# A change to a kernel

A Trainium2 kernel in Tile for eight cores. Each change is traced through the code before it is run; then its result is given, and at the end why.

## The inputs

From the reference program:

~~~python
kernel_name = 'mk_audio_tower_d1_tok_audfeat1024_r4_b59509'
~~~

The reference program's inputs, by name, type and shape, before any split over the cores:

~~~text
x: bfloat16 [64, 1, 750]
L0_tok_w1: bfloat16 [32, 1, 15]
L0_tok_b1: bfloat16 [32]
L0_tok_w2: bfloat16 [64, 32, 7]
L0_tok_b2: bfloat16 [64]
L0_tok_w3: bfloat16 [256, 64, 9]
L0_tok_b3: bfloat16 [256]
L0_tok_w4: bfloat16 [256, 8, 3]
L0_tok_b4: bfloat16 [256]
L0_tok_w5: bfloat16 [256, 256, 1]
L0_tok_b5: bfloat16 [256]
L0_tok_rope_freqs: bfloat16 [8]
L0_tok_norm_w: bfloat16 [256]
L0_attn_w_qkv: bfloat16 [256, 3072]
L0_attn_w_out: bfloat16 [1024, 256]
L0_attn_b_out: bfloat16 [256]
L0_attn_ln_gamma: bfloat16 [256]
L0_attn_ln_beta: bfloat16 [256]
L0_ffn_Wg: bfloat16 [256, 8]
L0_ffn_W1: bfloat16 [8, 256, 512]
L0_ffn_W2: bfloat16 [8, 512, 256]
~~~

## The kernel

This version passes the check below.

~~~python
import numpy as np
import ml_dtypes
import concourse.bass as bass
import concourse.tile as tile
from concourse import mybir
BF = mybir.dt.bfloat16
F32 = mybir.dt.float32
ACT = mybir.ActivationFunctionType
ALU = mybir.AluOpType
AX = mybir.AxisListType
CORES = ("core_a", "core_b", "hbm")
def input_shard_spec():
    return {"x": (CORES, None, None)}
def _consts():
    p = np.arange(128)
    gmask = ((p[:, None] % 32) // 8 == np.arange(32)[None, :] // 8).astype(np.float32)
    pswap = np.zeros((128, 128), np.float32)
    pswap[p, p ^ 1] = 1.0
    ma = np.zeros((128, 4, 32), np.float32)
    mb = np.zeros((128, 4, 20), np.float32)
    for b in range(4):
        for r in range(20):
            if r % 4 == b:
                ma[b, :, r] = 1.0
            else:
                mb[b, :, r] = -1.0e9
    oh = np.zeros((128, 8), np.float32)
    oh[p, (p % 16) // 2] = 1.0
    iota = np.tile(np.arange(8, dtype=np.float32), (128, 1))
    sgn = np.where(p % 2 == 0, 1.0, -1.0).astype(np.float32)[:, None]
    cols = [gmask, oh, iota, sgn, sgn], [pswap, ma.reshape(128, 128), mb.reshape(128, 80)]
    return [np.ascontiguousarray(np.concatenate(c, 1)).astype(ml_dtypes.bfloat16) for c in cols]
def kernel(tc, ins, outs):
    ET = mybir.EngineType
    with tc.manual_schedule(engines={ET.SP, ET.Activation, ET.DVE, ET.PE, ET.Pool}):
        _body(tc, ins, outs)
def _body(tc, ins, outs):
    nc = tc.nc
    V, S, G, T = nc.vector, nc.scalar, nc.gpsimd, nc.tensor
    out = outs[0]
    c1_d, c2_d = (nc.inline_tensor(c, name=f"c{i}_d") for i, c in enumerate(_consts()))
    def dap(name, offset, ap):
        return bass.AP(tensor=ins[name][:].tensor, offset=offset, ap=ap)
    def bc(ap, axis, n):
        a = [list(v) for v in ap.ap]
        a.insert(axis, [0, n])
        return bass.AP(tensor=ap.tensor, offset=ap.offset, ap=a)
    def bcol(ap):
        return bass.AP(tensor=ap.tensor, offset=ap.offset, ap=[list(ap.ap[0]), [0, 128]])
    with tc.sbuf_pool(name="sb", bufs=1) as sb:
        pools = []
        def push(name):
            pools.append(tc.psum_pool(name=name, bufs=1))
            pools.append(pools[-1].__enter__())
        def pop():
            pools.pop()
            pools.pop().__exit__(None, None, None)
        def t_(shape, dt, name):
            return sb.tile(shape, dt, name=name)
        def pt(name, dt=F32, bufs=4):
            return pools[-1].tile([128, 512 if dt == F32 else 1024], dt, name=name, tag="p", bufs=bufs)
        def pa(name, dt=F32, pool=1):
            return pools[pool].tile([128, 4, 512 if dt == F32 else 1024], dt, name=name, tag="A", bufs=1)
        def p8(name, dt=F32):
            return pt(name, dt, 8)
        fl = lambda x: x[:].rearrange("p a b -> p (a b)")
        f2 = lambda x: x.rearrange("p m n -> p (m n)")
        frow = t_([128, 8], BF, "frow")
        xs = t_([8, 840], BF, "xs")
        w1p = t_([32, 64], BF, "w1p")
        w2n = t_([64, 32, 7], BF, "w2n")
        w3n = t_([128, 2, 64, 9], BF, "w3n")
        w3r = t_([128, 9, 64], BF, "w3r")
        w3T = [t_([128, 4, 128], BF, f"w3T{m}") for m in range(2)]
        w3l = [t_([128, 128], BF, f"w3l{m}") for m in range(2)]
        w4n = t_([128, 2, 8, 3], BF, "w4n")
        w5n = t_([128, 2, 256], BF, "w5n")
        c1 = t_([128, 50], BF, "c1")
        c2 = t_([128, 336], BF, "c2")
        brow1 = t_([128, 128], BF, "brow1")
        brow2 = t_([128, 128], BF, "brow2")
        brow = t_([128, 1024], BF, "brow")
        nwp = t_([128, 2], BF, "nwp")
        gb = t_([128, 2, 2], BF, "gb")
        wg = t_([128, 2, 8], BF, "wg")
        wout = t_([128, 8, 256], BF, "wout")
        wqk = t_([128, 2, 2048], BF, "wqk")
        wvv = t_([128, 2, 1024], BF, "wvv")
        w1s = t_([128, 8, 2, 512], BF, "w1s")
        w2s = t_([128, 8, 4, 256], BF, "w2s")
        pswap, maskA, maskB = c2[:, 0:128], c2[:, 128:256], c2[:, 256:336]
        gmask, onehot, iota8, sgn = c1[:, 0:32], c1[:, 32:40], c1[0:40, 40:48], c1[:, 48:49]
        It = t_([128, 128], BF, "It")
        I = It[:]
        bmt = t_([128, 200], BF, "bmt")
        bm = bmt[:]
        onesA = t_([128, 128], BF, "onesA")
        onesB = t_([128, 128], BF, "onesB")
        onesN = t_([128, 128], BF, "onesN")
        one1 = t_([128, 32], BF, "one1")
        h2s = t_([128, 30, 8], BF, "h2s")
        h3p = t_([128, 2, 2, 7, 4], BF, "h3p")
        n1T = t_([128, 2, 2, 32], BF, "n1T")
        E = t_([128, 2, 8, 32], BF, "E")
        w2c = t_([128, 256], BF, "w2c")
        browc = t_([128, 256], BF, "browc")
        eps = t_([128, 4], F32, "eps")
        tc_ = t_([128, 2, 5, 8], F32, "tc_")
        S.preload_act_table_set("trig_and_small")
        ld = nc.sync.dma_start
        def vec_ld(q, out_, nm_):
            q(out=out_, in_=dap(nm_, 0, [[1, 128], [128, 2]]))
        def brow_ld(q, i, nm_):
            q(out=brow[0:1, 256 * i:256 + 256 * i], in_=dap(nm_, 0, [[0, 1], [1, 256]]))
        gd = G.dma_start
        gd(out=w2n[:], in_=ins["L0_tok_w2"][:, :, :])
        V.memset(w1p[:], 0.0)
        V.memset(xs[:, 0:32], 0.0)
        V.memset(xs[:, 780:840], 0.0)
        gd(out=w1p[:, 24:39], in_=ins["L0_tok_w1"][:, 0, :])
        ld(out=frow[:], in_=dap("L0_tok_rope_freqs", 0, [[0, 128], [1, 8]]))
        ld(out=xs[:, 31:781], in_=ins["x"][:, 0, :])
        V.memset(It[:], 1.0)
        V.memset(brow1[:], 0.0)
        G.affine_select(out=It[:], in_=It[:], pattern=[[-1, 128]], compare_op=ALU.is_equal, fill=0.0, base=0, channel_multiplier=1)
        V.memset(brow1[32:33, 0:96], -1.0e4)
        V.memset(brow1[64:65, 32:128], -1.0e4)
        V.memset(brow2[:], 0.0)
        gd(out=brow2[0:1, :].rearrange("o (r c) -> o r c", r=2), in_=dap("L0_tok_b2", 0, [[0, 1], [0, 2], [1, 64]]))
        for m in range(2):
            ld(out=w3n[:, m], in_=ins["L0_tok_w3"][128 * m:128 * m + 128, :, :])
        ld(out=brow1[0:1, :].rearrange("o (r c) -> o r c", r=4), in_=dap("L0_tok_b1", 0, [[0, 1], [0, 4], [1, 32]]))
        wq = ins["L0_attn_w_qkv"]
        ld(out=wqk[:, 0, 0:1024], in_=wq[0:128, 0:1024])
        ld(out=c1[:], in_=c1_d[:, :])
        ld(out=w4n[:], in_=ins["L0_tok_w4"][:, :, :].rearrange("(m p) c t -> p m c t", p=128))
        ld(out=wqk[:, 0, 1024:2048], in_=wq[0:128, 1024:2048])
        ld(out=w5n[:], in_=ins["L0_tok_w5"][:, :, 0].rearrange("(m p) c -> p m c", p=128))
        ld(out=c2[:], in_=c2_d[:, :])
        ld(out=wqk[:, 1], in_=wq[128:256, 0:2048])
        V.memset(brow[:], 0.0)
        vec_ld(gd, nwp[:], "L0_tok_norm_w")
        for i, nm_ in enumerate(("L0_tok_b3", "L0_tok_b4", "L0_tok_b5")):
            brow_ld(gd, i, nm_)
        for i, nm_ in enumerate(("L0_attn_ln_gamma", "L0_attn_ln_beta")):
            vec_ld(ld, gb[:, i, :], nm_)
        brow_ld(ld, 3, "L0_attn_b_out")
        ld(out=wg[:], in_=ins["L0_ffn_Wg"][:, :].rearrange("(k p) e -> p k e", p=128))
        ld(out=wout[:], in_=ins["L0_attn_w_out"][:, :].rearrange("(c p) n -> p c n", p=128))
        ld(out=wvv[:], in_=wq[:, 2048:3072].rearrange("(k p) n -> p k n", p=128))
        for i in range(4):
            ld(out=w1s[:, 2 * i:2 * i + 2], in_=ins["L0_ffn_W1"][2 * i:2 * i + 2, :, :].rearrange("e (k p) n -> p e k n", p=128))
        for i, n in ((0, 2), (2, 2), (4, 2), (6, 1), (7, 1)):
            ld(out=w2s[:, i:i + n], in_=ins["L0_ffn_W2"][i:i + n, :, :].rearrange("e (k p) n -> p e k n", p=128))
        for k in range(2):
            for t in range(5):
                V.memset(tc_[:, k, t, :], float(t / (2 * np.pi * (k + 1))))
        zt = t_([128, 80], F32, "zt")
        zr = t_([128, 80], F32, "zr")
        sn = t_([128, 10, 8], F32, "sn")
        V.tensor_tensor(out=zt[:].rearrange("p (a f) -> p a f", f=8), in0=tc_[:].rearrange("p k t f -> p (k t) f"), in1=bc(frow[:], 1, 10), op=ALU.mult)
        V.memset(bm, 0.0)
        V.tensor_scalar(out=zr[:], in0=zt[:], scalar1=12582912.0, scalar2=-12582912.0, op0=ALU.add, op1=ALU.add)
        V.memset(w2c[:], 0.0)
        V.tensor_tensor(out=zr[:], in0=zt[:], in1=zr[:], op=ALU.subtract)
        V.memset(bmt[0:1, :], 1.0)
        V.memset(bmt[32:33, 0:8], 1.0)
        V.memset(bmt[64:65, 192:200], 1.0)
        V.memset(h2s[:], 0.0)
        for m in range(2):
            V.memset(w3l[m][:], 0.0)
        S.activation(out=sn[:].rearrange("p a f -> p (a f)"), in_=zr[:], func=ACT.Sin, scale=6.283185)
        S.preload_act_table_set("gelu_and_others")
        push("ps0")
        w3p = w3n[:].rearrange("p m c t -> p m t c")
        w2p = w2n[:].rearrange("m c t -> m t c")
        w3f = w3r[:].rearrange("p t c -> p (t c)")
        pX = p8("pX", BF)
        for g in range(25):
            T.transpose(pX[0:39, 8 * g:8 * g + 8], xs[:, 32 * g:32 * g + 39], I[0:8, 0:8])
        xT = t_([128, 200], BF, "xT")
        V.memset(xT[:], 0.0)
        w1T = t_([128, 128], BF, "w1T")
        V.memset(w1T[:], 0.0)
        V.tensor_copy(out=xT[0:39, :], in_=pX[0:39, 0:200])
        pW = p8("pW", BF)
        for j in range(4):
            T.transpose(pW[0:39, 32 * j:32 * j + 32], w1p[:, 24 - 8 * j:63 - 8 * j], I[0:32, 0:32])
        V.tensor_copy(out=w1T[0:39, :], in_=pW[0:39, 0:128])
        G.tensor_copy(out=w3r[:], in_=w3p[:, 1])
        pB0 = p8("pB0", BF)
        def t0(a, k):
            T.transpose(pB0[64 * k:64 * k + 64, a * 128:a * 128 + 128], w3p[:, 0, 2 * a + k, :], I)
        p1 = p8("p1")
        pW2_ = p8("pW2_", BF)
        for k in range(7):
            o = 128 if k < 4 else 64
            T.transpose(pW2_[32 * (k % 4):32 * (k % 4) + 32, o:o + 64], w2p[:, k, :], I[0:64, 0:64])
        V.tensor_copy(out=w2c[:, 128:192], in_=pW2_[:, 128:192])
        V.tensor_copy(out=w2c[0:96, 64:128], in_=pW2_[0:96, 64:128])
        T.matmul(p1[:, 0:200], lhsT=brow1[:], rhs=bm, start=True, stop=False)
        T.matmul(p1[:, 0:200], lhsT=w1T[:], rhs=xT[:], start=False, stop=True)
        h1 = t_([128, 25, 8], BF, "h1")
        S.activation(out=fl(h1), in_=p1[:, 0:200], func=ACT.Gelu)
        def w3_out(m, pB, copy):
            copy(out=w3T[m][:].rearrange("p a n -> p (a n)"), in_=pB[:, 0:512])
            copy(out=w3l[m][0:64, :], in_=pB[0:64, 512:640])
        for a in range(4):
            for k in range(2):
                t0(a, k)
        T.transpose(pB0[0:64, 512:640], w3p[:, 0, 8, :], I)
        p2 = p8("p2")
        T.matmul(p2[:, 0:184], lhsT=brow2[:], rhs=bm[:, 0:184], start=True, stop=False)
        for i, o in enumerate((128, 64, 0)):
            T.matmul(p2[:, 0:184], lhsT=w2c[:, o:o + 128], rhs=h1[:, i:i + 23, :].rearrange("p u b -> p (u b)"), start=False, stop=i == 2)
        w3_out(0, pB0, S.copy)
        S.activation(out=h2s[:, 4:27, :].rearrange("p u b -> p (u b)"), in_=p2[:, 0:184], func=ACT.Gelu)
        cf = t_([128, 10, 8], F32, "cf")
        cs = t_([128, 10], F32, "cs")
        cq = t_([128, 5], F32, "cq")
        nwq = t_([128, 2], F32, "nwq")
        nwf = t_([128, 2], F32, "nwf")
        cA = t_([128, 2, 2, 5, 4], BF, "cA")
        sB = t_([128, 2, 2, 5, 4], BF, "sB")
        pB1 = p8("pB1", BF)
        for a in range(4):
            T.transpose(pB1[:, a * 128:a * 128 + 128], w3f[:, 128 * a:128 * a + 128], I)
        T.transpose(pB1[0:64, 512:640], w3f[:, 512:576], I)
        V.memset(h3p[:], 0.0)
        w4b = t_([128, 2, 3, 32], BF, "w4b")
        w4c = t_([128, 6, 32], BF, "w4c")
        w4T = t_([128, 6, 128], BF, "w4T")
        V.memset(w4T[:], 0.0)
        for m in range(2):
            V.tensor_tensor(
                out=w4b[:, m].rearrange("p t (g i) -> p t g i", i=8), in0=bc(w4n[:, m].rearrange("p c t -> p t c"), 2, 4),
                in1=bc(gmask.rearrange("p (g i) -> p g i", i=8), 1, 3), op=ALU.mult)
        V.tensor_tensor(out=cf[:], in0=sn[:], in1=bc(onehot, 1, 10), op=ALU.mult)
        V.transpose(w4c[:].rearrange("p a n -> p (a n)"), w4b[:].rearrange("p m t n -> p (m t n)"))
        for q in range(4):
            V.tensor_copy(out=w4T[32 * q:32 * q + 32, :, 32 * q:32 * q + 32], in_=w4c[32 * q:32 * q + 32, :, :])
        w3_out(1, pB1, V.tensor_copy)
        V.tensor_reduce(out=cs[:], in_=cf[:], axis=AX.X, op=ALU.add)
        w5T = t_([128, 2, 256], BF, "w5T")
        pB3 = p8("pB3", BF)
        for k in range(2):
            for m in range(2):
                T.transpose(pB3[:, k * 256 + m * 128:k * 256 + m * 128 + 128], w5n[:, m, 128 * k:128 * k + 128], I)
        pN = p8("pN")
        T.matmul(pN[:, 0:2], lhsT=pswap, rhs=nwp[:], start=True, stop=True)
        S.copy(out=fl(w5T), in_=pB3[:, 0:512])
        p3 = p8("p3")
        h2v = h2s[:].rearrange("p q (h b) -> p q h b", h=2)
        for m in range(2):
            T.matmul(p3[:, 40 * m:40 * m + 40], lhsT=brow[:, 128 * m:128 + 128 * m], rhs=bm[:, 0:40], start=True, stop=False)
            o = p3[:, 40 * m:40 * m + 40].rearrange("p (h v b) -> p h v b", h=2, v=5)
            for a in range(4):
                r = h2v[:, 2 * a:2 * a + 21:5, :, :].rearrange("p q h b -> p h q b")
                T.matmul(o, lhsT=w3T[m][:, a, :], rhs=r, start=False, stop=False)
            r = h2v[:, 8:29:5, :, :].rearrange("p q h b -> p h q b")
            T.matmul(o, lhsT=w3l[m][:], rhs=r, start=False, stop=True)
        h3f = h3p[:].rearrange("p m h v b -> p m h (v b)")
        S.activation(out=h3f[:, :, :, 4:24], in_=p3[:, 0:80].rearrange("p (m h n) -> p m h n", m=2, h=2), func=ACT.Gelu)
        ex4 = lambda a: bc(bc(a, 2, 4), 1, 2)
        V.scalar_tensor_tensor(out=cq[:], in0=cs[:, 5:10], scalar=-2.0, in1=cs[:, 5:10], op0=ALU.mult, op1=ALU.mult)
        V.tensor_scalar(out=nwf[:], in0=nwp[:], scalar1=1.0, scalar2=None, op0=ALU.mult)
        V.tensor_scalar(out=cq[:], in0=cq[:], scalar1=1.0, scalar2=None, op0=ALU.add)
        V.tensor_scalar(out=nwq[:], in0=pN[:, 0:2], scalar1=sgn, scalar2=None, op0=ALU.mult)
        for m in range(2):
            V.tensor_scalar(out=cA[:, m], in0=ex4(cq[:]), scalar1=nwf[:, m:m + 1], scalar2=None, op0=ALU.mult)
        for m in range(2):
            V.tensor_scalar(out=sB[:, m], in0=ex4(cs[:, 0:5]), scalar1=nwq[:, m:m + 1], scalar2=None, op0=ALU.mult)
        cAf = cA[:].rearrange("p m h t b -> p (m h t b)")
        sBf = sB[:].rearrange("p m h t b -> p (m h t b)")
        G.memset(onesA[:], 1.0 / 256)
        G.memset(onesB[:], 1.0e-5 / 256)
        G.memset(onesN[:], -1.0 / 256)
        for i, v in enumerate((1.0e-13, 1.0e-8, 1.0e-6, 1.0e-5)):
            G.memset(eps[:, i:i + 1], v)
        G.memset(one1[:], 1.0)
        G.memset(browc[:], 0.0)
        p4 = p8("p4")
        for m in range(2):
            o = p4[:, 40 * m:40 * m + 40]
            T.matmul(o, lhsT=brow[:, 256 + 128 * m:384 + 128 * m], rhs=bm[:, 0:40], start=True, stop=False)
            for k in range(3):
                T.matmul(o.rearrange("p (h n) -> p h n", h=2), lhsT=w4T[:, 3 * m + k, :], rhs=h3f[:, m, :, 4 * k:4 * k + 20], start=False, stop=k == 2)
        h4 = t_([128, 2, 40], BF, "h4")
        S.activation(out=fl(h4), in_=p4[:, 0:80], func=ACT.Gelu)
        p5 = p8("p5")
        for m in range(2):
            o = p5[:, 40 * m:40 * m + 40]
            T.matmul(o, lhsT=brow[:, 512 + 128 * m:640 + 128 * m], rhs=bm[:, 0:40], start=True, stop=False)
            for k in range(2):
                T.matmul(o, lhsT=w5T[:, k, 128 * m:128 * m + 128], rhs=h4[:, k, :], start=False, stop=k == 1)
        h5 = t_([128, 2, 40], BF, "h5")
        S.activation(out=f2(h5[:]), in_=p5[:, 0:80], func=ACT.Gelu)
        S.preload_act_table_set("natural_log_exp_and_others")
        pop()
        push("psA")
        push("ps1")
        hA = t_([128, 2, 40], BF, "hA")
        hB = t_([128, 2, 40], BF, "hB")
        sq5 = t_([128, 2, 40], BF, "sq5")
        sqc = t_([128, 2, 40], BF, "sqc")
        cenb = t_([128, 2, 40], BF, "cenb")
        ms = t_([128, 8], F32, "ms")
        wbn = t_([128, 8], BF, "wbn")
        V.tensor_tensor(out=f2(hA[:]), in0=f2(h5[:]), in1=cAf, op=ALU.mult)
        V.tensor_tensor(out=f2(hB[:]), in0=f2(h5[:]), in1=sBf, op=ALU.mult)
        G.tensor_tensor(out=f2(sq5[:]), in0=f2(h5[:]), in1=f2(h5[:]), op=ALU.mult)
        pq = [pt("pq0"), pt("pq1")]
        pH = pt("pH")
        pS2 = pt("pS2")
        pS = pa("pS")[:, 0, :]
        cenp = pH[:, 0:80].rearrange("p (m n) -> p m n", m=2)
        hup = pS2[:, 120:200].rearrange("p (m n) -> p m n", m=2)
        for i, (st, hx) in enumerate(((I, hA), (pswap, hB))):
            T.matmul(cenp, lhsT=st, rhs=hx[:], start=i == 0, stop=False)
            for k in range(2):
                T.matmul(cenp, lhsT=onesN[:], rhs=bc(hx[:, k, :], 1, 2), start=False, stop=i == 1 and k == 1)
        V.memset(n1T[:], 0.0)
        V.memset(E[:].rearrange("p h a n -> p (h a n)"), 0.0)
        V.tensor_copy(out=f2(cenb[:]), in_=pH[:, 0:80])
        V.tensor_tensor(out=f2(sqc[:]), in0=f2(cenb[:]), in1=f2(cenb[:]), op=ALU.mult)
        for m in range(2):
            T.matmul(pS[:, 0:40], lhsT=onesB[:], rhs=sq5[:, m, :], start=m == 0, stop=False)
        def proj(b, cs_):
            for c in cs_:
                for w in range(2):
                    col = 1024 * w + 128 * (4 * b + c)
                    for k in range(2):
                        T.matmul(pq[b][:, (2 * c + w) * 40:(2 * c + w) * 40 + 40], lhsT=wqk[:, k, col:col + 128], rhs=cenb[:, k, :], start=k == 0, stop=k == 1)
        proj(0, range(2))
        for m in range(2):
            T.matmul(pS[:, 0:40], lhsT=onesA[:], rhs=sqc[:, m, :], start=False, stop=m == 1)
        proj(0, range(2, 4))
        proj(1, range(4))
        for m in range(2):
            T.matmul(pS2[:, 40:80], lhsT=onesA[:], rhs=sq5[:, m, :], start=m == 0, stop=m == 1)
        T.matmul(hup, lhsT=I, rhs=hA[:], start=True, stop=False)
        T.matmul(hup, lhsT=pswap, rhs=hB[:], start=False, stop=True)
        for m in range(2):
            T.matmul(pS2[:, 100:101], lhsT=onesA[:], rhs=gb[:, 1, m:m + 1], start=m == 0, stop=m == 1)
        g1 = t_([128, 40], F32, "g1")
        r1 = t_([128, 40], F32, "r1")
        S.activation(out=g1[:], in_=pS[:, 0:40], func=ACT.Ln, bias=eps[:, 0:1])
        S.activation(out=g1[:], in_=g1[:], func=ACT.Exp, scale=-0.5)
        S.activation(out=r1[:], in_=pS2[:, 40:80], func=ACT.Ln, bias=eps[:, 1:2])
        S.activation(out=r1[:], in_=r1[:], func=ACT.Exp, scale=-0.5)
        dg = t_([128, 2, 128], BF, "dg")
        gng = t_([128, 2], BF, "gng")
        mb_ = t_([1, 1], F32, "mb_")
        V.tensor_reduce(out=mb_[:], in_=brow[0:1, 768:1024], axis=AX.X, op=ALU.add)
        for m in range(2):
            V.tensor_scalar(out=dg[:, m, :], in0=I, scalar1=gb[:, 0, m:m + 1], scalar2=None, op0=ALU.mult)
        V.tensor_scalar(out=gng[:], in0=gb[:, 0, :], scalar1=-1.0 / 256, scalar2=None, op0=ALU.mult)
        qk = t_([128, 8, 2, 40], BF, "qk")
        for b in range(2):
            V.tensor_tensor(out=qk[:, 4 * b:4 * b + 4].rearrange("p c w n -> p (c w) n"), in0=pq[b][:, 0:320].rearrange("p (a n) -> p a n", n=40), in1=bc(g1[:], 1, 8), op=ALU.mult)
        V.tensor_scalar(out=mb_[:], in0=mb_[:], scalar1=-1.0 / 256, scalar2=None, op0=ALU.mult)
        S.activation(out=browc[0:1, :], in_=brow[0:1, 768:1024], func=ACT.Identity, bias=mb_[0:1, 0:1])
        V.tensor_tensor(out=n1T[:, :, :, 0:20], in0=cenb[:].rearrange("p m (h n) -> p m h n", h=2), in1=bc(g1[:].rearrange("p (h n) -> p h n", h=2), 1, 2), op=ALU.mult)
        btc = t_([128, 2], F32, "btc")
        hr = t_([128, 2, 40], F32, "hr")
        hcr = t_([128, 2, 40], F32, "hcr")
        hrb = t_([128, 2, 40], F32, "hrb")
        hrc = t_([128, 2, 40], F32, "hrc")
        wt = [wout[:]]
        for n in (128, 64, 32):
            nx = t_([128, 8, n], F32, f"wt{n}")
            G.tensor_tensor(out=nx[:], in0=wt[-1][:, :, 0:n], in1=wt[-1][:, :, n:2 * n], op=ALU.add)
            wt.append(nx[:])
        pS4 = pa("pS4")
        for j in range(4):
            T.matmul(pS4[:, j, 0:80], lhsT=maskA, rhs=maskB, start=True, stop=False, skip_group_check=True)
        for c in range(8):
            c2i, x = c // 2, c % 2
            for half in range(2):
                g = 2 * x + half
                for j in range(4):
                    T.matmul(
                        pS4[32 * g:32 * g + 20, j, 20 * c2i:20 * c2i + 20],
                        lhsT=qk[32 * j:32 * j + 32, c, 0, 20 * half:20 * half + 20],
                        rhs=qk[32 * j:32 * j + 32, c, 1, 20 * half:20 * half + 20],
                        start=False, stop=True, skip_group_check=True, tile_position=(32 * j, 32 * g),
                    )
        wv = wvv[:].rearrange("p k (c x n) -> p k c x n", c=4, x=2)
        pV = pt("pV")
        for x in range(2):
            for k in range(2):
                T.matmul(pV[64 * x:64 * x + 64, :], lhsT=n1T[:, k].rearrange("p h n -> p (h n)"), rhs=wv[:, k, :, x, :], start=k == 0, stop=k == 1)
        S4v = pS4[:, :, 0:80].rearrange("p j (c n) -> p j c n", c=4)
        mx = t_([128, 2, 4, 2], F32, "mx")
        sc = t_([128, 2, 8, 20], F32, "sc")
        PT = t_([128, 2, 8, 32], BF, "PT")
        vs = [t_([128, 256], BF, f"vs{hf}") for hf in range(2)]
        sh = lambda hf: S4v[:, :, 2 * hf:2 * hf + 2, :]
        for hf in range(2):
            V.tensor_reduce(out=mx[:, hf], in_=sh(hf), axis=AX.X, op=ALU.max)
        for hf in range(2):
            V.tensor_tensor(out=sc[:, hf].rearrange("p (j c) n -> p j c n", j=4), in0=sh(hf), in1=bc(mx[:, hf], 3, 20), op=ALU.subtract)
            S.activation(out=E[:, hf, :, 0:20], in_=sc[:, hf], func=ACT.Exp, scale=float(32 ** -0.5))
        for hf in range(2):
            S.copy(out=vs[hf][:], in_=pV[:, 256 * hf:256 * hf + 256])
        for hf in range(2):
            V.transpose(PT[:, hf].rearrange("p a n -> p (a n)"), E[:, hf].rearrange("p a n -> p (a n)"))
        V.tensor_tensor(out=hcr[:], in0=cenp, in1=bc(r1[:], 1, 2), op=ALU.mult)
        V.tensor_tensor(out=hr[:], in0=hup, in1=bc(r1[:], 1, 2), op=ALU.mult)
        V.tensor_tensor(out=btc[:], in0=gb[:, 1, :], in1=bc(pS2[:, 100:101], 1, 2)[:, :, 0], op=ALU.subtract)
        G.tensor_tensor(out=hrc[:], in0=hcr[:], in1=bc(btc[:], 2, 40), op=ALU.add)
        G.tensor_tensor(out=hrb[:], in0=hr[:], in1=bc(gb[:, 1, :], 2, 40), op=ALU.add)
        V.tensor_reduce(out=ms[:], in_=wt[-1], axis=AX.X, op=ALU.add)
        V.tensor_scalar(out=wbn[:], in0=ms[:], scalar1=-1.0 / 256, scalar2=None, op0=ALU.mult)
        pop()
        push("psB")
        pO = [pa("pO0"), pa("pO1", pool=3)]
        rec = [t_([128, 4, 40], F32, f"rec{hf}") for hf in range(2)]
        oT = [t_([128, 4, 40], BF, f"oT{hf}") for hf in range(2)]
        for hf in range(2):
            for j in range(4):
                for g in range(4):
                    T.matmul(
                        pO[hf][32 * j:32 * j + 32, g, 0:40].rearrange("p (c n) -> p c n", c=2),
                        lhsT=one1[32 * g:32 * g + 20, :], rhs=PT[32 * g:32 * g + 20, hf, 2 * j:2 * j + 2, 0:20],
                        start=True, stop=True, skip_group_check=True, tile_position=(32 * g, 32 * j),
                    )
            for j in range(4):
                for g in range(4):
                    for c in range(2):
                        T.matmul(
                            pO[hf][32 * j:32 * j + 32, g, 40 + 20 * c:60 + 20 * c],
                            lhsT=vs[hf][32 * g:32 * g + 20, 128 * c + 32 * j:128 * c + 32 * j + 32], rhs=PT[32 * g:32 * g + 20, hf, 2 * j + c, 0:20],
                            start=True, stop=True, skip_group_check=True, tile_position=(32 * g, 32 * j),
                        )
            S.activation(out=rec[hf][:], in_=pO[hf][:, :, 0:40], func=ACT.Ln)
        for hf in range(2):
            S.activation(out=rec[hf][:], in_=rec[hf][:], func=ACT.Exp, scale=-1.0)
            V.tensor_tensor(out=oT[hf][:], in0=pO[hf][:, :, 40:80], in1=rec[hf][:], op=ALU.mult)
        pW2 = pa("pW2")[:, 0, :]
        oTv = [o[:].rearrange("p (x h) (c n) -> p x h c n", x=2, c=2) for o in oT]
        aov = pW2[:, 0:80].rearrange("p (m n) -> p m n", m=2)
        for m in range(2):
            T.matmul(pW2[:, 40 * m:40 * m + 40], lhsT=browc[:, 128 * m:128 * m + 128], rhs=bm[:, 0:40], start=m == 0, stop=False, skip_group_check=True)
        for c in range(8):
            r = oTv[c // 4][:, c % 2, :, (c // 2) % 2, :]
            T.matmul(pW2[:, 0:80].rearrange("p (m h n) -> p m h n", m=2, h=2), lhsT=bcol(wbn[:, c:c + 1]), rhs=bc(r, 1, 2), start=False, stop=False, skip_group_check=True)
            for m in range(2):
                o = pW2[:, 40 * m:40 * m + 40]
                T.matmul(o.rearrange("p (h n) -> p h n", h=2), lhsT=wout[:, c, 128 * m:128 * m + 128], rhs=r, start=False, stop=c == 7, skip_group_check=True)
        sqa = t_([128, 2, 40], BF, "sqa")
        aob = t_([128, 2, 40], BF, "aob")
        S.activation(out=f2(sqa[:]), in_=pW2[:, 0:80], func=ACT.Square)
        V.tensor_copy(out=f2(aob[:]), in_=pW2[:, 0:80])
        pop()
        push("ps2")
        pT_ = pt("pT_")
        pT2 = pt("pT2")
        for m in range(2):
            T.matmul(pT_[:, 0:40], lhsT=onesA[:], rhs=sqa[:, m, :], start=m == 0, stop=m == 1)
        t1c = pT2[:, 0:80].rearrange("p (m n) -> p m n", m=2)
        for m in range(2):
            T.matmul(t1c, lhsT=bcol(gng[:, m:m + 1]), rhs=bc(aob[:, m, :], 1, 2), start=m == 0, stop=False, skip_group_check=True)
        for m in range(2):
            T.matmul(t1c[:, m, :], lhsT=dg[:, m, :], rhs=aob[:, m, :], start=False, stop=True, skip_group_check=True)
        g2 = t_([128, 40], F32, "g2")
        S.activation(out=g2[:], in_=pT_[:, 0:40], func=ACT.Ln, bias=eps[:, 2:3])
        S.activation(out=g2[:], in_=g2[:], func=ACT.Exp, scale=-0.5)
        t1 = t_([128, 2, 40], F32, "t1")
        V.tensor_tensor(out=t1[:], in0=aov, in1=bc(gb[:, 0, :], 2, 40), op=ALU.mult)
        h2c = t_([128, 2, 40], F32, "h2c")
        n2 = t_([128, 2, 40], BF, "n2")
        V.tensor_tensor(out=h2c[:], in0=t1c, in1=bc(g2[:], 1, 2), op=ALU.mult)
        V.tensor_tensor(out=f2(n2[:]), in0=f2(h2c[:]), in1=f2(hrc[:]), op=ALU.add)
        sq2 = t_([128, 2, 40], BF, "sq2")
        S.activation(out=f2(sq2[:]), in_=f2(n2[:]), func=ACT.Square)
        h2r = t_([128, 2, 40], F32, "h2r")
        h2b = t_([128, 2, 40], BF, "h2b")
        G.tensor_tensor(out=h2r[:], in0=t1[:], in1=bc(g2[:], 1, 2), op=ALU.mult)
        for m in range(2):
            perm = lambda x: x.rearrange("p (h t b) -> p h t b", h=2, t=5)
            G.tensor_tensor(out=h2b[:, m, :].rearrange("p (h b t) -> p h t b", h=2, b=4), in0=perm(h2r[:, m, :]), in1=perm(hrb[:, m, :]), op=ALU.add)
        pR = pt("pR")
        for k in range(2):
            T.matmul(pR[0:40, 0:8], lhsT=n2[:, k, :], rhs=wg[:, k, :], start=k == 0, stop=k == 1)
        pE, pY = [], []
        cbs = t_([128, 8, 40], BF, "cbs")
        hE = [t_([128, 2, 4, 40], BF, f"hE{b}") for b in range(4)]
        hQ = [t_([128, 2, 4, 40], BF, f"hQ{b}") for b in range(4)]
        z = [t_([128, 2, 2, 40], BF, f"z{b}") for b in range(4)]
        hbt = lambda x: x.rearrange("p (h t b) -> p h b t", h=2, t=5)
        flat = lambda x: x[:].rearrange("p e c n -> p (e c n)")
        def w1_mm(b):
            pE.append(pt(f"pE{b}"))
            for ei in range(2):
                for hc in range(4):
                    o = pE[b][:, 160 * ei + 40 * hc:160 * ei + 40 * hc + 40].rearrange("p (h b t) -> p h b t", h=2, b=4)
                    for k in range(2):
                        T.matmul(o, lhsT=w1s[:, 2 * b + ei, k, 128 * hc:128 * hc + 128], rhs=hbt(n2[:, k, :]), start=k == 0, stop=k == 1)
        def relu(b):
            S.activation(out=flat(hE[b]), in_=pE[b][:, 0:320], func=ACT.Relu)
        def sq(b):
            V.tensor_tensor(out=flat(hQ[b]), in0=flat(hE[b]), in1=flat(hE[b]), op=ALU.mult)
        def w2_mm(b, eis=(0, 1)):
            pY.append(pt(f"pY{len(pY)}"))
            for ei in eis:
                for m in range(2):
                    for hc in range(4):
                        T.matmul(pY[-1][:, 80 * ei + 40 * m:80 * ei + 40 * m + 40], lhsT=w2s[:, 2 * b + ei, hc, 128 * m:128 * m + 128], rhs=hQ[b][:, ei, hc, :], start=hc == 0, stop=hc == 3)
        lg = t_([40, 8], F32, "lg")
        m8 = t_([40, 8], F32, "m8")
        nm = t_([40, 1], F32, "nm")
        i8 = t_([40, 8], mybir.dt.uint32, "i8")
        i8f = t_([40, 2], F32, "i8f")
        ex = t_([40, 8], F32, "ex")
        zs = t_([40, 4], F32, "zs")
        em = t_([40, 8], F32, "em")
        cb = t_([40, 8], BF, "cb")
        g3 = t_([40, 3], F32, "g3")
        w1_mm(0)
        pU = pt("pU")
        for m in range(2):
            T.matmul(pU[0:40, 0:1], lhsT=sq2[:, m, :], rhs=onesA[:, 0:1], start=m == 0, stop=m == 1)
        w1_mm(1)
        S.activation(out=g3[:, 0:1], in_=pU[0:40, 0:1], func=ACT.Ln, bias=eps[0:40, 3:4])
        S.activation(out=g3[:, 1:2], in_=g3[:, 0:1], func=ACT.Exp, scale=-0.5)
        relu(0)
        V.tensor_copy(out=lg[:], in_=pR[0:40, 0:8])
        V.max(out=m8[:], in_=lg[:])
        V.max_index(out=i8[:], in_max=m8[:], in_values=lg[:])
        V.tensor_copy(out=i8f[:], in_=i8[:, 0:2])
        V.tensor_scalar(out=em[:], in0=iota8, scalar1=i8f[:, 0:1], scalar2=None, op0=ALU.is_equal)
        V.tensor_scalar(out=nm[:], in0=m8[:, 0:1], scalar1=-1.0, scalar2=g3[:, 1:2], op0=ALU.mult, op1=ALU.mult)
        S.activation(out=ex[:], in_=lg[:], func=ACT.Exp, scale=g3[:, 1:2], bias=nm[:, 0:1], accum_out=zs[:, 0:1])
        V.scalar_tensor_tensor(out=em[:], in0=iota8, scalar=i8f[:, 1:2], in1=em[:], op0=ALU.is_equal, op1=ALU.max)
        sq(0)
        w1_mm(2)
        w1_mm(3)
        relu(1)
        S.activation(out=g3[:, 2:3], in_=g3[:, 0:1], func=ACT.Exp, scale=-1.0)
        relu(2)
        relu(3)
        V.scalar_tensor_tensor(out=em[:], in0=em[:], scalar=1.0, in1=ex[:], op0=ALU.mult, op1=ALU.mult, accum_out=zs[:, 1:2])
        V.scalar_tensor_tensor(out=zs[:, 2:3], in0=zs[:, 0:1], scalar=1.0e-8, in1=zs[:, 1:2], op0=ALU.mult, op1=ALU.add)
        V.reciprocal(out=zs[:, 3:4], in_=zs[:, 2:3])
        sq(1)
        V.tensor_scalar(out=cb[:], in0=em[:], scalar1=zs[:, 3:4], scalar2=g3[:, 2:3], op0=ALU.mult, op1=ALU.mult)
        sq(2)
        sq(3)
        w2_mm(0)
        w2_mm(1)
        pC = pa("pC")[:, 0, :]
        for e in range(8):
            T.matmul(pC[:, 40 * e:40 * e + 40].rearrange("p (h b t) -> p h b t", h=2, b=4), lhsT=bcol(cb[:, e:e + 1]), rhs=hbt(I[0:40, 0:40]), start=True, stop=True)
        S.copy(out=cbs[:].rearrange("p e n -> p (e n)"), in_=pC[:, 0:320])
        w2_mm(2)
        w2_mm(3, (0,))
        w2_mm(3, (1,))
        for b in range(4):
            if b == 3:
                break
            V.tensor_tensor(out=z[b][:], in0=pY[b][:, 0:160].rearrange("p (e m n) -> p e m n", e=2, m=2), in1=bc(cbs[:, 2 * b:2 * b + 2, :], 2, 2), op=ALU.mult)
        for ei in range(2):
            V.tensor_tensor(out=z[3][:, ei], in0=pY[3 + ei][:, 80 * ei:80 * ei + 80].rearrange("p (m n) -> p m n", m=2), in1=bc(cbs[:, 6 + ei, :], 1, 2), op=ALU.mult)
        pF = [pt("pF0"), pt("pF1")]
        mine = t_([40, 256], BF, "mine")
        for m in range(2):
            T.matmul(pF[m][0:40, 0:128], lhsT=h2b[:, m, :], rhs=I, start=True, stop=False)
        for e in range(8):
            for m in range(2):
                T.matmul(pF[m][0:40, 0:128], lhsT=z[e // 2][:, e % 2, m, :], rhs=I, start=False, stop=e == 7)
        S.copy(out=mine[:, 0:128], in_=pF[0][0:40, 0:128])
        V.tensor_copy(out=mine[:, 128:256], in_=pF[1][0:40, 0:128])
        every = t_([40, 8, 256], BF, "every")
        with tc.collective(replica_groups=[list(range(8))], shared_outs=[every[:]], sems=1) as cc:
            (recv,) = cc.sems
            cc.remote_dma_broadcast_einops(every[:], mine[:], remote_sem=recv, repeat="R p f -> S p R f")
            cc.wait_inc(recv, 16, acquire=[every[:]])
        ov = out[:, :, :].rearrange("(r b) t f -> (b t) r f", r=8)
        nc.sync.dma_start(out=ov, in_=every[:])
        pop()
        pop()
~~~

## The check

Each version is built for the chip and then run in the instruction-level simulator with its race detector on. The run must end, and the outputs must be finite and agree with the reference within bounds. A version can fail by a data race, a semaphore race, a deadlock, NaN or inf, wrong values, a read of memory that it has not written, or a refusal by the build. The simulator fills memory that was never written with NaN and refuses most reads of bytes that still belong to an earlier tile. Tile gives a tile its slot at its first write; tiles of one tag take their slots in the order in which the code first writes them, while other ready work may be reordered; a deadlock over slots is found when the kernel is built.

## Change 1, to the kernel above

~~~diff
--- before.py
+++ after.py
@@ -13,23 +13,11 @@
     return {"x": (CORES, None, None)}
 def _consts():
     p = np.arange(128)
-    gmask = ((p[:, None] % 32) // 8 == np.arange(32)[None, :] // 8).astype(np.float32)
-    pswap = np.zeros((128, 128), np.float32)
-    pswap[p, p ^ 1] = 1.0
-    ma = np.zeros((128, 4, 32), np.float32)
-    mb = np.zeros((128, 4, 20), np.float32)
-    for b in range(4):
-        for r in range(20):
-            if r % 4 == b:
-                ma[b, :, r] = 1.0
-            else:
-                mb[b, :, r] = -1.0e9
-    oh = np.zeros((128, 8), np.float32)
-    oh[p, (p % 16) // 2] = 1.0
-    iota = np.tile(np.arange(8, dtype=np.float32), (128, 1))
-    sgn = np.where(p % 2 == 0, 1.0, -1.0).astype(np.float32)[:, None]
-    cols = [gmask, oh, iota, sgn, sgn], [pswap, ma.reshape(128, 128), mb.reshape(128, 80)]
-    return [np.ascontiguousarray(np.concatenate(c, 1)).astype(ml_dtypes.bfloat16) for c in cols]
+    gmask = (p[:, None] % 32) // 8 == np.arange(32)[None, :] // 8
+    onehot = (p[:, None] % 16) // 2 == np.arange(8)[None, :]
+    iota = np.tile(np.arange(8), (128, 1))
+    sgn = np.tile(np.where(p % 2 == 0, 1, -1)[:, None], (1, 2))
+    return np.concatenate([gmask, onehot, iota, sgn], 1).astype(ml_dtypes.bfloat16)
 def kernel(tc, ins, outs):
     ET = mybir.EngineType
     with tc.manual_schedule(engines={ET.SP, ET.Activation, ET.DVE, ET.PE, ET.Pool}):
@@ -38,7 +26,7 @@
     nc = tc.nc
     V, S, G, T = nc.vector, nc.scalar, nc.gpsimd, nc.tensor
     out = outs[0]
-    c1_d, c2_d = (nc.inline_tensor(c, name=f"c{i}_d") for i, c in enumerate(_consts()))
+    c1_d = nc.inline_tensor(_consts(), name="c1_d")
     def dap(name, offset, ap):
         return bass.AP(tensor=ins[name][:].tensor, offset=offset, ap=ap)
     def bc(ap, axis, n):
@@ -76,7 +64,9 @@
         w4n = t_([128, 2, 8, 3], BF, "w4n")
         w5n = t_([128, 2, 256], BF, "w5n")
         c1 = t_([128, 50], BF, "c1")
-        c2 = t_([128, 336], BF, "c2")
+        pswap_t = t_([128, 128], BF, "pswap_t")
+        masks = t_([128, 208], BF, "masks")
+        vr = t_([128, 128], BF, "vr")
         brow1 = t_([128, 128], BF, "brow1")
         brow2 = t_([128, 128], BF, "brow2")
         brow = t_([128, 1024], BF, "brow")
@@ -88,7 +78,7 @@
         wvv = t_([128, 2, 1024], BF, "wvv")
         w1s = t_([128, 8, 2, 512], BF, "w1s")
         w2s = t_([128, 8, 4, 256], BF, "w2s")
-        pswap, maskA, maskB = c2[:, 0:128], c2[:, 128:256], c2[:, 256:336]
+        pswap, maskA, maskB = pswap_t[:], masks[:, 0:128], masks[:, 128:208]
         gmask, onehot, iota8, sgn = c1[:, 0:32], c1[:, 32:40], c1[0:40, 40:48], c1[:, 48:49]
         It = t_([128, 128], BF, "It")
         I = It[:]
@@ -108,8 +98,8 @@
         tc_ = t_([128, 2, 5, 8], F32, "tc_")
         S.preload_act_table_set("trig_and_small")
         ld = nc.sync.dma_start
-        def vec_ld(q, out_, nm_):
-            q(out=out_, in_=dap(nm_, 0, [[1, 128], [128, 2]]))
+        def vec_ld(q, i, nm_):
+            q(out=vr[2 * i:2 * i + 2, :], in_=dap(nm_, 0, [[128, 2], [1, 128]]))
         def brow_ld(q, i, nm_):
             q(out=brow[0:1, 256 * i:256 + 256 * i], in_=dap(nm_, 0, [[0, 1], [1, 256]]))
         gd = G.dma_start
@@ -126,6 +116,7 @@
         V.memset(brow1[32:33, 0:96], -1.0e4)
         V.memset(brow1[64:65, 32:128], -1.0e4)
         V.memset(brow2[:], 0.0)
+        V.memset(vr[:], 0.0)
         gd(out=brow2[0:1, :].rearrange("o (r c) -> o r c", r=2), in_=dap("L0_tok_b2", 0, [[0, 1], [0, 2], [1, 64]]))
         for m in range(2):
             ld(out=w3n[:, m], in_=ins["L0_tok_w3"][128 * m:128 * m + 128, :, :])
@@ -136,14 +127,13 @@
         ld(out=w4n[:], in_=ins["L0_tok_w4"][:, :, :].rearrange("(m p) c t -> p m c t", p=128))
         ld(out=wqk[:, 0, 1024:2048], in_=wq[0:128, 1024:2048])
         ld(out=w5n[:], in_=ins["L0_tok_w5"][:, :, 0].rearrange("(m p) c -> p m c", p=128))
-        ld(out=c2[:], in_=c2_d[:, :])
         ld(out=wqk[:, 1], in_=wq[128:256, 0:2048])
         V.memset(brow[:], 0.0)
-        vec_ld(gd, nwp[:], "L0_tok_norm_w")
+        vec_ld(gd, 0, "L0_tok_norm_w")
         for i, nm_ in enumerate(("L0_tok_b3", "L0_tok_b4", "L0_tok_b5")):
             brow_ld(gd, i, nm_)
         for i, nm_ in enumerate(("L0_attn_ln_gamma", "L0_attn_ln_beta")):
-            vec_ld(ld, gb[:, i, :], nm_)
+            vec_ld(ld, 1 + i, nm_)
         brow_ld(ld, 3, "L0_attn_b_out")
         ld(out=wg[:], in_=ins["L0_ffn_Wg"][:, :].rearrange("(k p) e -> p k e", p=128))
         ld(out=wout[:], in_=ins["L0_attn_w_out"][:, :].rearrange("(c p) n -> p c n", p=128))
@@ -188,6 +178,12 @@
             T.transpose(pW[0:39, 32 * j:32 * j + 32], w1p[:, 24 - 8 * j:63 - 8 * j], I[0:32, 0:32])
         V.tensor_copy(out=w1T[0:39, :], in_=pW[0:39, 0:128])
         G.tensor_copy(out=w3r[:], in_=w3p[:, 1])
+        sw = lambda x: x.rearrange("p (n two) -> p n two", two=2)
+        for k in range(2):
+            G.tensor_copy(out=sw(pswap)[:, :, k], in_=sw(I)[:, :, 1 - k])
+        G.memset(masks[:], 0.0)
+        G.tensor_copy(out=masks[0:4, 0:128].rearrange("p (r b) -> p r b", b=4), in_=bc(I[0:4, 0:4], 1, 32))
+        G.tensor_scalar(out=masks[0:4, 128:208], in0=masks[0:4, 0:80], scalar1=-1.0, scalar2=1.0e9, op0=ALU.add, op1=ALU.mult)
         pB0 = p8("pB0", BF)
         def t0(a, k):
             T.transpose(pB0[64 * k:64 * k + 64, a * 128:a * 128 + 128], w3p[:, 0, 2 * a + k, :], I)
@@ -247,7 +243,11 @@
             for m in range(2):
                 T.transpose(pB3[:, k * 256 + m * 128:k * 256 + m * 128 + 128], w5n[:, m, 128 * k:128 * k + 128], I)
         pN = p8("pN")
-        T.matmul(pN[:, 0:2], lhsT=pswap, rhs=nwp[:], start=True, stop=True)
+        T.matmul(pN[:, 0:2], lhsT=vr[:], rhs=I[:, 0:2], start=True, stop=True)
+        V.tensor_copy(out=nwf[:], in_=pN[:, 0:2])
+        V.tensor_copy(out=nwp[:], in_=nwf[:])
+        pN2 = p8("pN2")
+        T.matmul(pN2[:, 0:2], lhsT=pswap, rhs=nwp[:], start=True, stop=True)
         S.copy(out=fl(w5T), in_=pB3[:, 0:512])
         p3 = p8("p3")
         h2v = h2s[:].rearrange("p q (h b) -> p q h b", h=2)
@@ -263,9 +263,8 @@
         S.activation(out=h3f[:, :, :, 4:24], in_=p3[:, 0:80].rearrange("p (m h n) -> p m h n", m=2, h=2), func=ACT.Gelu)
         ex4 = lambda a: bc(bc(a, 2, 4), 1, 2)
         V.scalar_tensor_tensor(out=cq[:], in0=cs[:, 5:10], scalar=-2.0, in1=cs[:, 5:10], op0=ALU.mult, op1=ALU.mult)
-        V.tensor_scalar(out=nwf[:], in0=nwp[:], scalar1=1.0, scalar2=None, op0=ALU.mult)
         V.tensor_scalar(out=cq[:], in0=cq[:], scalar1=1.0, scalar2=None, op0=ALU.add)
-        V.tensor_scalar(out=nwq[:], in0=pN[:, 0:2], scalar1=sgn, scalar2=None, op0=ALU.mult)
+        V.tensor_scalar(out=nwq[:], in0=pN2[:, 0:2], scalar1=sgn, scalar2=None, op0=ALU.mult)
         for m in range(2):
             V.tensor_scalar(out=cA[:, m], in0=ex4(cq[:]), scalar1=nwf[:, m:m + 1], scalar2=None, op0=ALU.mult)
         for m in range(2):
@@ -338,10 +337,9 @@
         proj(1, range(4))
         for m in range(2):
             T.matmul(pS2[:, 40:80], lhsT=onesA[:], rhs=sq5[:, m, :], start=m == 0, stop=m == 1)
+        T.matmul(pS2[:, 104:108], lhsT=vr[:], rhs=I[:, 2:6], start=True, stop=True)
         T.matmul(hup, lhsT=I, rhs=hA[:], start=True, stop=False)
         T.matmul(hup, lhsT=pswap, rhs=hB[:], start=False, stop=True)
-        for m in range(2):
-            T.matmul(pS2[:, 100:101], lhsT=onesA[:], rhs=gb[:, 1, m:m + 1], start=m == 0, stop=m == 1)
         g1 = t_([128, 40], F32, "g1")
         r1 = t_([128, 40], F32, "r1")
         S.activation(out=g1[:], in_=pS[:, 0:40], func=ACT.Ln, bias=eps[:, 0:1])
@@ -352,20 +350,19 @@
         gng = t_([128, 2], BF, "gng")
         mb_ = t_([1, 1], F32, "mb_")
         V.tensor_reduce(out=mb_[:], in_=brow[0:1, 768:1024], axis=AX.X, op=ALU.add)
-        for m in range(2):
-            V.tensor_scalar(out=dg[:, m, :], in0=I, scalar1=gb[:, 0, m:m + 1], scalar2=None, op0=ALU.mult)
-        V.tensor_scalar(out=gng[:], in0=gb[:, 0, :], scalar1=-1.0 / 256, scalar2=None, op0=ALU.mult)
         qk = t_([128, 8, 2, 40], BF, "qk")
         for b in range(2):
             V.tensor_tensor(out=qk[:, 4 * b:4 * b + 4].rearrange("p c w n -> p (c w) n"), in0=pq[b][:, 0:320].rearrange("p (a n) -> p a n", n=40), in1=bc(g1[:], 1, 8), op=ALU.mult)
         V.tensor_scalar(out=mb_[:], in0=mb_[:], scalar1=-1.0 / 256, scalar2=None, op0=ALU.mult)
         S.activation(out=browc[0:1, :], in_=brow[0:1, 768:1024], func=ACT.Identity, bias=mb_[0:1, 0:1])
+        V.tensor_copy(out=gb[:].rearrange("p a b -> p (a b)"), in_=pS2[:, 104:108])
         V.tensor_tensor(out=n1T[:, :, :, 0:20], in0=cenb[:].rearrange("p m (h n) -> p m h n", h=2), in1=bc(g1[:].rearrange("p (h n) -> p h n", h=2), 1, 2), op=ALU.mult)
         btc = t_([128, 2], F32, "btc")
         hr = t_([128, 2, 40], F32, "hr")
         hcr = t_([128, 2, 40], F32, "hcr")
         hrb = t_([128, 2, 40], F32, "hrb")
         hrc = t_([128, 2, 40], F32, "hrc")
+        V.tensor_tensor(out=hcr[:], in0=cenp, in1=bc(r1[:], 1, 2), op=ALU.mult)
         wt = [wout[:]]
         for n in (128, 64, 32):
             nx = t_([128, 8, n], F32, f"wt{n}")
@@ -391,6 +388,9 @@
             for k in range(2):
                 T.matmul(pV[64 * x:64 * x + 64, :], lhsT=n1T[:, k].rearrange("p h n -> p (h n)"), rhs=wv[:, k, :, x, :], start=k == 0, stop=k == 1)
         S4v = pS4[:, :, 0:80].rearrange("p j (c n) -> p j c n", c=4)
+        pBm = pt("pBm")
+        for m in range(2):
+            T.matmul(pBm[:, 0:1], lhsT=onesA[:], rhs=gb[:, 1, m:m + 1], start=m == 0, stop=m == 1)
         mx = t_([128, 2, 4, 2], F32, "mx")
         sc = t_([128, 2, 8, 20], F32, "sc")
         PT = t_([128, 2, 8, 32], BF, "PT")
@@ -403,13 +403,15 @@
             S.activation(out=E[:, hf, :, 0:20], in_=sc[:, hf], func=ACT.Exp, scale=float(32 ** -0.5))
         for hf in range(2):
             S.copy(out=vs[hf][:], in_=pV[:, 256 * hf:256 * hf + 256])
+        V.tensor_tensor(out=hr[:], in0=hup, in1=bc(r1[:], 1, 2), op=ALU.mult)
+        V.tensor_tensor(out=btc[:], in0=gb[:, 1, :], in1=bc(pBm[:, 0:1], 1, 2)[:, :, 0], op=ALU.subtract)
         for hf in range(2):
             V.transpose(PT[:, hf].rearrange("p a n -> p (a n)"), E[:, hf].rearrange("p a n -> p (a n)"))
-        V.tensor_tensor(out=hcr[:], in0=cenp, in1=bc(r1[:], 1, 2), op=ALU.mult)
-        V.tensor_tensor(out=hr[:], in0=hup, in1=bc(r1[:], 1, 2), op=ALU.mult)
-        V.tensor_tensor(out=btc[:], in0=gb[:, 1, :], in1=bc(pS2[:, 100:101], 1, 2)[:, :, 0], op=ALU.subtract)
         G.tensor_tensor(out=hrc[:], in0=hcr[:], in1=bc(btc[:], 2, 40), op=ALU.add)
         G.tensor_tensor(out=hrb[:], in0=hr[:], in1=bc(gb[:, 1, :], 2, 40), op=ALU.add)
+        for m in range(2):
+            V.tensor_scalar(out=dg[:, m, :], in0=I, scalar1=gb[:, 0, m:m + 1], scalar2=None, op0=ALU.mult)
+        V.tensor_scalar(out=gng[:], in0=gb[:, 0, :], scalar1=-1.0 / 256, scalar2=None, op0=ALU.mult)
         V.tensor_reduce(out=ms[:], in_=wt[-1], axis=AX.X, op=ALU.add)
         V.tensor_scalar(out=wbn[:], in0=ms[:], scalar1=-1.0 / 256, scalar2=None, op0=ALU.mult)
         pop()
~~~

### Trace

1. Hunks in order.
 - `_consts()` returns one [128, 50] array; the `c2_d` constant and its load go.
 - SBUF: `c2` (672 B per partition) becomes `pswap_t` (256), `masks` (416) and `vr` (256), a growth of 256 B.
 - `vec_ld` writes rows `vr[2i:2i+2]`, with a memset of `vr` before it.
 - Pool builds `pswap` and `masks` after the `w3r` copy.
 - ps0: `pN` now multiplies `vr` by `I[:, 0:2]`, DVE fills `nwf` and `nwp`, and a new tile `pN2` (tag "p", 8 slots) holds the swapped product.
 - ps1: `pS2[:, 104:108]` receives gamma and beta, `gb` is copied from it, and the mean of beta moves to a new tile `pBm` (tag "p", 4 slots).
 - `hcr`, `hr`, `btc`, `dg` and `gng` move.

2. Constants. The new widths are 32 + 8 + 8 + 2 = 50, which matches `c1`. The slices 0:32, 32:40, 40:48 and 48:49 still meet gmask, onehot, iota and sgn. The onehot condition `(p % 16) // 2 == column` names the same elements as the old scatter. Booleans and integers concatenate to integers before the cast to bf16, and every value is small and exact.

3. Does `vr` hold the right rows? Norm weight has i = 0 (rows 0, 1), gamma i = 1 (rows 2, 3), beta i = 2 (rows 4, 5). The source `[[128, 2], [1, 128]]` gives row m = vec[128m : 128m+128]. The matmul computes lhsT.T @ rhs, so `pN[p, n] = vr[n, p]`, which is vec[128n + p], the old layout of `nwp`. For `I[:, 2:6]`, n = 0 is vr[2] (gamma, m = 0), n = 1 is vr[3], and n = 3 is vr[5] (beta, m = 1). The flattened `gb` index 2i + m is the same order. Rows 6 to 127 are read with K = 128; `V.memset(vr[:], 0.0)` is traced before all three loads, so no row is unwritten. Each sum has one nonzero product of a bf16 value and 1, so it is exact.

4. Is `pswap` right? For k = 0, `pswap[p, 2n] = I[p, 2n+1]`; for p = 1 that sets column 0. For k = 1, `pswap[p, 2n+1] = I[p, 2n]`; for p = 0 that sets column 1, and for p = 126 column 127. Thus column p ^ 1 is set, and the two copies cover all 128 columns. `It` comes from `G.affine_select`, earlier on the same engine. The Trainium skill's GPSIMD page warns that consecutive Pool instructions do not order different cores; here each partition reads only itself, so one core serves both sides.

5. Are the masks equivalent? `masks[p, 4r+b] = I[p, b]` for p below 4, so row p has ones where the column mod 4 equals p. For lhsT, column m = 32g + r', and 32 is a multiple of 4, so the test is r' mod 4 = p. For rhs, column 20c + r has the same residue as r because 20 is a multiple of 4. `(x - 1) * 1e9` gives 0 at matches and -1e9 elsewhere; partitions 4 to 127 stay 0 from `G.memset(masks[:], 0.0)`. The read of columns 0:80 and the write of 128:208 do not overlap.

6. One difference: old `ma` was zero for r' from 20 to 31, and these are now ones. Do those rows leak? In `pS4`, rows 20 to 31 of each quadrant become 0 or -1e9 instead of 0. Their maximum is 0, so `E` gets finite 1 or 0. `V.transpose` works in 32×32 blocks, so these rows become PT columns 20 to 31, while every use reads `0:20` in that dimension. No consumer exists, so the suspicion closes.

7. ps0 slots. First writes run pX, pW, pW2_, p1, pB0, p2, pB1, pB3, pN, pN2, p3, p4, p5. The ninth to thirteenth tiles need five earlier ones freed: pX, pW, pW2_, p1 and pB0, in turn. Their readers are the xT, w1T, w2c copies, the h1 Gelu and `w3_out(0, ...)`, all before. Does the PE → DVE → PE trip for `pN2` cycle? PE waits for `nwp`; DVE reaches it after `w3_out(1, pB1, ...)` and the `cs` reduction, and pB1's transposes precede on PE. No cycle. `nwf`, allocated earlier, is written by the copy before `cA` reads it.

8. ps1 slots, four. First writes: pH (cenp), pq0, pq1, pS2, then pV, then pBm. If pV takes pH's slot it waits for `hcr`, now right after `n1T` on DVE. `hcr` needs `r1`, whose S instructions need pS2's finished matmuls. pBm then takes pq0's or pq1's slot, free after the two `qk` products. Neither release waits on later PE work. The only intervening S dependency is `browc`, after `r1` and fed by `mb_` after `qk`; no loop forms.

9. pS2 accumulation groups. 40:80 finishes both terms; 104:108 is one start/stop matmul; hup at 120:200 starts and finishes. A start clears bits over the bank but not data, and no group is open when another starts. The columns are disjoint.

10. Bank collision? The DVE copy into `gb` reads pS2[:, 104:108] while ScalarE may run `r1`'s Ln from pS2[:, 40:80]; nothing in the data orders them. The skill's PSUM page counts reads against reads as collisions. Tile, however, serializes a same-bank pair of two engines within one tensor, and both are views of `pS2`. The same ordering serves `sqa` and `aob`, which read pW2 from two engines without a data link.

11. Moved readers of `gb`. The DVE copy precedes `pBm`'s matmuls, `btc`, `hrc`, `hrb`, `dg` and `gng` in the trace. `pBm` sums onesA times beta for m = 0 and 1 with start/stop as before, and `btc` subtracts column 0. `dg` and `gng` are written before the `t1c` matmuls. `hr` reads hup before the pool is popped.

12. Legality. `hcr`, `hr` and `btc` each take one PSUM input. The new Pool instructions touch only SBUF, starting at partition 0, with immediates. DMA writes to partitions 2:4 and 4:6 carry two 256 B rows. No removed load leaves an orphan reader: `c2` is gone from every alias, and `nwp` and `gb` now have DVE writers.

13. Weighing: layouts, masks and slot order all check. The riskiest access is the DVE read of pS2 for `gb` beside ScalarE's `r1` read; the shared tile name, on which Tile orders same-bank pairs, closes it. Next is `pBm` as a sixth tile over four slots, closed by the early `hcr` and `qk`. The forecast is a pass.

Verdict before the run: it passes the check (chance of passing: 88 in 100).

### Result

The version passed the check.

## Why change 1 passed

A near version read memory that it had not written, or went out of bounds:

~~~text
concourse.bass_interp.WorkerFailure: Worker process crashed during simulation: 1 (exit code 1), 2 (exit code 1), 3 (exit code 1), 4 (exit code 1), 5 (exit code 1), 6 (exit code 1), 7 (exit code 1), 8 (exit code 1)
Worker 1 raised RuntimeError: Attempt to read data for sbuf tensor pswap_t_112 (id: 19) accessed memory that's uninitialized
(The other workers' errors are in this exception's `raised`, and on stderr.)
~~~

From that version to this one:

~~~diff
--- before.py
+++ after.py
@@ -179,4 +179,10 @@
         V.tensor_copy(out=w1T[0:39, :], in_=pW[0:39, 0:128])
         G.tensor_copy(out=w3r[:], in_=w3p[:, 1])
+        sw = lambda x: x.rearrange("p (n two) -> p n two", two=2)
+        for k in range(2):
+            G.tensor_copy(out=sw(pswap)[:, :, k], in_=sw(I)[:, :, 1 - k])
+        G.memset(masks[:], 0.0)
+        G.tensor_copy(out=masks[0:4, 0:128].rearrange("p (r b) -> p r b", b=4), in_=bc(I[0:4, 0:4], 1, 32))
+        G.tensor_scalar(out=masks[0:4, 128:208], in0=masks[0:4, 0:80], scalar1=-1.0, scalar2=1.0e9, op0=ALU.add, op1=ALU.mult)
         pB0 = p8("pB0", BF)
         def t0(a, k):
@@ -266,10 +272,4 @@
         cAf = cA[:].rearrange("p m h t b -> p (m h t b)")
         sBf = sB[:].rearrange("p m h t b -> p (m h t b)")
-        sw = lambda x: x.rearrange("p (n two) -> p n two", two=2)
-        for k in range(2):
-            G.tensor_copy(out=sw(pswap)[:, :, k], in_=sw(I)[:, :, 1 - k])
-        G.memset(masks[:], 0.0)
-        G.tensor_copy(out=masks[0:4, 0:128].rearrange("p (r b) -> p r b", b=4), in_=bc(I[0:4, 0:4], 1, 32))
-        G.tensor_scalar(out=masks[0:4, 128:208], in0=masks[0:4, 0:80], scalar1=-1.0, scalar2=1.0e9, op0=ALU.add, op1=ALU.mult)
         G.memset(onesA[:], 1.0 / 256)
         G.memset(onesB[:], 1.0e-5 / 256)
~~~

The place most easily broken is the first read of `pswap`. Its bytes used to come from the `c2` load; now only Pool's two strided copies `G.tensor_copy(out=sw(pswap)[:, :, k], in_=sw(I)[:, :, 1 - k])` write them. The first reader is `T.matmul(pN2[:, 0:2], lhsT=pswap, rhs=nwp[:], start=True, stop=True)`.

In the passing version the copies are written right after `G.tensor_copy(out=w3r[:], in_=w3p[:, 1])`, well before that matmul, so the read depends on them. Together they fill all 128 columns, k = 0 the even ones and k = 1 the odd ones.

The near version has the same copies after `sBf`, behind the matmul in the text. Tile tracks dependencies as the instructions are traced, so a write written later cannot feed an earlier read; at best it waits for that read. The message names `pswap_t_112` as uninitialized; the reading instruction is not printed, but the `pN2` matmul is the only read of `pswap` ahead of the old position. The rule comes from the message and the traced order in the code.

The masks moved too, but their first use, in `pS4`, comes after both positions.

On a chip. No chip run of this version is shown, and a pass in the simulator leaves that open.

The trace in hindsight. The forecast was right. Step 4 found the written columns complete, and step 7 followed the trip through `pN2`, but neither quoted the order that decided it: Pool's copies of `pswap` stand before the `pN2` matmul. Step 12 came nearest, with `c2` gone "from every alias", yet it named DVE writers for `nwp` and `gb` only. Step 13 called the `gb` read of pS2 the riskiest; the near version broke at `pswap`.

Step 13 calls `pBm` "a sixth tile over four slots"; that count is right, and step 8's list agrees. 

The pass settles the slot doubts of steps 7 and 8. The check as described names no PSUM bank collision, so the bank doubt of step 10 still rests on the ordering rule that step 10 cites.

To carry over. When a constant that was loaded is instead built on an engine, find its first read in the text, under the new tile's name, and check that every builder instruction is written before it.
